# A change to a kernel

A Trainium2 kernel in raw Bass. Each change is traced through the code before it is run; then its result is given, and at the end why.

## The inputs

From the reference program:

~~~python
kernel_name = 'mk_cond_seq_d4_seqx_r2_28f49e'
~~~

The reference program's inputs, by name, type and shape:

~~~text
x: float32 [8, 512, 512]
cond_2048: float32 [8, 1024]
cond_1024: float32 [8, 512]
mask_BxS_ik0: int32 [8, 512]
mask_BxSx1_fk1: float32 [8, 512, 1]
mask_BxS_ff1: float32 [8, 512]
L0_cond_norm_scale: float32 [512]
L0_cond_norm_bias: float32 [512]
L0_cond_Wq: float32 [512, 512]
L0_cond_bq: float32 [512]
L0_cond_Wk: float32 [512, 512]
L0_cond_bk: float32 [512]
L0_cond_Wv: float32 [512, 512]
L0_cond_bv: float32 [512]
L0_cond_film_emb_W: float32 [1024, 1024]
L0_cond_film_emb_b: float32 [1024]
L0_cond_film_norm_scale: float32 [512]
L0_cond_film_norm_bias: float32 [512]
L0_cond_film_out_W: float32 [512, 512]
L0_cond_film_out_b: float32 [512]
L1_cond_ln_w: float32 [512]
L1_cond_ln_b: float32 [512]
L1_cond_Wq: float32 [512, 512]
L1_cond_bq: float32 [512]
L1_cond_Wk: float32 [512, 512]
L1_cond_bk: float32 [512]
L1_cond_Wv: float32 [512, 512]
L1_cond_bv: float32 [512]
L1_cond_W_emb: float32 [1024, 1024]
L1_cond_b_emb: float32 [1024]
L1_cond_ln2_w: float32 [512]
L1_cond_ln2_b: float32 [512]
L1_cond_W_out: float32 [512, 512]
L1_cond_b_out: float32 [512]
L2_cond_norm_w: float32 [512]
L2_cond_norm_b: float32 [512]
L2_cond_q_w: float32 [512, 512]
L2_cond_q_b: float32 [512]
L2_cond_k_w: float32 [512, 512]
L2_cond_k_b: float32 [512]
L2_cond_v_w: float32 [512, 512]
L2_cond_v_b: float32 [512]
L2_cond_emb_w: float32 [1024, 1024]
L2_cond_emb_b: float32 [1024]
L2_cond_sb_norm_w: float32 [512]
L2_cond_sb_norm_b: float32 [512]
L2_cond_out_w: float32 [512, 512]
L2_cond_out_b: float32 [512]
L3_cond_norm1_g: float32 [512]
L3_cond_norm1_b: float32 [512]
L3_cond_norm2_g: float32 [512]
L3_cond_norm2_b: float32 [512]
L3_cond_Wx: float32 [1024, 512]
L3_cond_bx: float32 [1024]
L3_cond_Wz: float32 [1024, 512]
L3_cond_bz: float32 [1024]
L3_cond_Wf: float32 [512, 1024]
L3_cond_bf: float32 [512]
L3_cond_Wada: float32 [1536, 1024]
L3_cond_bada: float32 [1536]
L3_cond_Wc1: float32 [1024, 1024]
L3_cond_bc1: float32 [1024]
L3_cond_Wc2: float32 [1024, 1024]
L3_cond_bc2: float32 [1024]
L3_cond_Wdbc1: float32 [96, 1024]
L3_cond_Wdt1: float32 [1024, 64]
L3_cond_bdt1: float32 [1024]
L3_cond_Alog1: float32 [1024, 16]
L3_cond_Dp1: float32 [1024]
L3_cond_Wdbc2: float32 [96, 1024]
L3_cond_Wdt2: float32 [1024, 64]
L3_cond_bdt2: float32 [1024]
L3_cond_Alog2: float32 [1024, 16]
L3_cond_Dp2: float32 [1024]
~~~

## The kernel

This version passes the check below. Parts that the changes do not touch are left out, as marked.

~~~python
import concourse.bass as bass
from concourse import mybir
from contextlib import ExitStack
F32 = mybir.dt.float32
I32 = mybir.dt.int32
ALU = mybir.AluOpType
ACT = mybir.ActivationFunctionType
AX = mybir.AxisListType
P = 128
B = 8
T = 512
D = 512
E = 1024
N = 16
R = 64
TT = T // P
DT = D // P
# ... lines 18 to 21 left out
NW, NB, BQ, BK, FS, FH, N2W, N2B = range(8)
G2, B2, BX, BC, BZ, BDT, DPC = 0, 4, 8, 16, 32, 40, 56
class Stages:
    def __init__(self, plan):
        self.plan, self.first, self.by, self.per = plan, {}, [], {}
        for name, n, engine in plan:
            self.first[name] = len(self.by)
            self.by += [engine] * n
        for engine in set(self.by):
# ... lines 31 to 34 left out
    def drained(self, b, name, k=0):
        at = self.first[name] + k
        engine = self.by[at]
        return engine, (b + 1) * self.per[engine] + self.by[: at + 1].count(engine)
    def before(self, b, name, k, ring):
        at = self.first[name] + k - ring
        if at >= 0:
            engine = self.by[at]
            return engine, (b + 1) * self.per[engine] + self.by[: at + 1].count(engine)
        engine = self.by[at + self.n]
        return engine, b * self.per[engine] + self.by[: at + self.n + 1].count(engine)
def absent(stages, eng, semaphore, by, b, first, n=1):
    plan = stages.plan
    at = [i[0] for i in plan].index(first)
    count = lambda part: sum(k for _, k, engine in part if by in ("pe", engine))
    if not count(plan[at:at + n]):
        return
    before = (b + 1) * count(plan) + count(plan[:at])
# ... lines 53 to 65 left out
def prologue(nc, sems, d, mod_all, banks, ahead):
    PIECES, LAG = 9, 5
    with ExitStack() as ctx:
        sb = lambda n, s, t=F32: ctx.enter_context(nc.sbuf_tensor("pro_" + n, s, t))
        sem = lambda n: sems.take("pro_" + n)
        ident, x, xn, w_qk = ahead["ident"], ahead["x"], ahead["xn"], ahead["w"][0:2]
# ... lines 72 to 86 left out
        rows = [sb(f"rows{i}", [P, 512]) for i in range(2)]
# ... lines 88 to 110 left out
        with nc.Block() as block:
# ... lines 112 to 168 left out
            def _(pe):
# ... lines 170 to 206 left out
                def bias(s, h):
# ... lines 208 to 265 left out
            def _(dve):
# ... lines 267 to 276 left out
                col = lambda l, v: cols[:, l, v * DT:(v + 1) * DT].unsqueeze(2).broadcast_to([P, DT, B])
                def modulation(i):
# ... lines 279 to 286 left out
                    gain, shift = mod_all["gain"][:, l, :, :], mod_all["shift"][:, l, :, :]
# ... lines 288 to 344 left out
def attention_layer(nc, sems, d, mod_all, banks, layer, x_in, x_out, ahead):
    H = (16, 8, 16)[layer]
    dh = D // H
# ... lines 348 to 358 left out
        return banks[(4 if name in ("V", "YT", "K", "Q") else 0) + k]
    pre = f"l{layer}_"
    HG = 4
    NG = H // HG
    UNITS = TT * H
    with ExitStack() as ctx:
        sb = lambda n, s, t=F32: ctx.enter_context(nc.sbuf_tensor(pre + n, s, t))
        sem = lambda n: sems.take(pre + n)
        w, ident, xn = ahead["w"], ahead["ident"], ahead["xn"]
        cols = sb("cols", [P, 8 * DT])
        rows = sb("rows", [P, 3, D])
# ... lines 370 to 377 left out
        xn_t = sb("xn_t", [P, DT, T])
        k_t = sb("k_t", [P, DT, T])
        v_tm = sb("v_tm", [P, TT, D])
        q_t = sb("q_t", [P, DT, T])
# ... lines 382 to 391 left out
        if linear:
# ... lines 393 to 395 left out
            h_t = sb("h_t", [P, DT, T])
            attn = sb("attn", [P, DT, P])
        else:
            prob = sb("prob", [P, 2 * HG, T])
            prob_t = sb("prob_t", [P, 2, HG, TT, T])
            y_t = sb("y_t", [P, DT, T])
            y, h_t = prob[:, 0:TT, :], prob[:, TT:2 * TT, :]
# ... lines 403 to 421 left out
        pt_full, pt_ready, pv_done, y_drained = sem("pt_full"), sem("pt_ready"), sem("pv_done"), sem("y_drained")
        x_turned, x_moved, k_turned, k_moved = sem("x_turned"), sem("x_moved"), sem("k_turned"), sem("k_moved")
        xn_t_ready = sem("xn_t_ready")
        def wait_bank(pe, b, name, k):
            if linear:
                engine, count = st.before(b, name, k, 8)
# ... lines 428 to 438 left out
        def wait_drained(b, name, k):
            engine, count = st.drained(b, name, k)
            return drained[engine], count
# ... lines 442 to 504 left out
        def attention_act(act, b):
            def exps(g):
                for i in range(HG):
                    u = g * HG + i
                    act.wait_ge(s_drained, b * UNITS + u + 1)
                    h = (g // TT) * HG + i
                    act.activation(prob[:, u % (2 * HG), :], prob[:, u % (2 * HG), :], ACT.Exp, scale=-1.0,
                                   bias=s_max[:, u:u + 1],
                                   accum_out=q_sum[:, g % TT, h:h + 1]).then_inc(p_ready, 1)
# ... lines 514 to 553 left out
        with nc.Block() as block:
            @block.sync
            def _(sp):
# ... lines 557 to 561 left out
                sp.dma_start(mask_in[0][:, :], d[f"mask{layer}"][0].broadcast_to([P, T])).then_inc(mask_loaded[0], 16)
                sp.dma_start(rows[:, :, :].rearrange("p r n -> p (r n)"),
                             d["att_rows"][layer:layer + 1, :].broadcast_to([P, 3 * D])).then_inc(const_loaded, 16)
                sp.dma_start(block_mask[:, :], d["block_masks"][:, 1 if dh == 64 else 0, :]).then_inc(const_loaded, 16)
                sp.dma_start(keep_in[:, :], d[f"mask{layer}_t"]).then_inc(const_loaded, 16)
                def load(b, j):
                    sp.dma_start(x[j][:, :, :], x_in[b].rearrange("(t p) n -> p t n", p=P)).then_inc(x_loaded[j], 16)
                    sp.dma_start(mask_in[j][:, :], d[f"mask{layer}"][b].broadcast_to([P, T])).then_inc(mask_loaded[j], 16)
# ... lines 570 to 666 left out
            def _(act):
                act.wait_ge(cols_loaded, 16)
                col = lambda v, k: cols[:, v * DT + k:v * DT + k + 1]
# ... lines 670 to 677 left out
                def next_norms(b):
# ... lines 679 to 681 left out
                    for k in range(DT):
                        act.activation(xn_t[:, k, :].rearrange("p (t i r) -> p t i r", t=TT, i=4),
                                       xn[:, k, :].rearrange("p (i t r) -> p t i r", t=TT, i=4), ACT.Identity,
                                       scale=col(NW, k), bias=col(NB, k)).then_inc(xn_t_ready, 1)
                def next_k(b):
                    for k in range(DT):
                        drain(b, "K", k, k_t[:, k, :], ACT.Identity, bias=col(BK, k))
                def next_q(b):
                    for k in range(DT):
                        drain(b, "Q", k, q_t[:, k, :], ACT.Identity, bias=col(BQ, k))
# ... lines 692 to 699 left out
                def body(b, pair, j, last):
                    if linear:
# ... lines 702 to 705 left out
                        for k in range(DT):
                            drain(b, "TQ", k, q_t[:, k, :], ACT.Copy)
# ... lines 708 to 713 left out
                    for k in range(DT):
                        drain(b, "TY", k, h_t[:, k, :], ACT.Silu,
                              scale=mod_all["gain"][:, layer, k, bass.ds(b, 1)],
                              bias=mod_all["shift"][:, layer, k, bass.ds(b, 1)])
# ... lines 718 to 798 left out
            def _(dve):
# ... lines 800 to 805 left out
                col = lambda v, k: cols[:, v * DT + k:v * DT + k + 1]
                def norm_stats(b, src, out, agg, stats_sem, agg_sem):
                    for t in range(TT):
                        dve.bn_stats(out[:, t, :], src[:, t, :]).then_inc(stats_sem, 1)
# ... lines 810 to 930 left out
                if layer == 0:
# ... lines 932 to 941 left out
def softmax_layer(nc, sems, d, mod_all, banks, x_in, x_out, ahead):
    layer, H = 2, 16
    dh = D // H
    HG = 4
    GROUPS = (H // HG) * TT
# ... lines 947 to 953 stand in the diff
        around = [("YT", b - 1), ("T", b + 1), ("K", b + 1), ("Q", b + 1), ("TY", b - 1), ("V", b + 1), ("O", b - 1)]
        mine = [(name, c, k) for name, c in around for k in range(4)]
        for i, part in enumerate(mine):
            if 0 <= part[1] < B:
                at = 2 + i * 2 * (GROUPS - 1) // len(mine)
                slots.setdefault((b * GROUPS + at // 2, at % 2), []).append(part)
                order.append(part)
    order += [(name, B - 1, k) for name in ("YT", "TY", "O") for k in range(4)]
    silu_at = {}
    for (step, h), parts in slots.items():
        for name, b, k in parts:
            if name == "TY" and k == 3:
                silu_at[step + h, 1 - h] = b
# ... lines 967 to 972 stand in the diff
    with ExitStack() as ctx:
        sb = lambda n, s: ctx.enter_context(nc.sbuf_tensor("l2_" + n, s, F32))
        sem = lambda n: sems.take("l2_" + n)
        two = range(2)
        w, ident, x, xn, xs = ahead["w"], ahead["ident"], ahead["x"], ahead["xn"], ahead["xs"]
        cols = sb("cols", [P, 8 * DT])
        rows = sb("rows", [P, 2, D])
# ... lines 980 to 983 left out
        mask_add = [sb(f"mask_add{j}", [P, T]) for j in two]
        out, x_stored = ahead["out"], ahead["x_stored"]
        xn_t = sb("xn_t", [P, DT, T])
        k_t = [sb(f"k_t{j}", [P, DT, T]) for j in two]
        q_t = [sb(f"q_t{j}", [P, DT, T]) for j in two]
        v_tm = [sb(f"v_tm{j}", [P, TT, D]) for j in two]
        prob, prob_b = sb("prob", [P, 2 * HP, T]), sb("prob_b", [P, 2 * HP, T])
        prob_t = sb("prob_t", [P, PT_RING, HP, TT * P])
        prob_bt = sb("prob_bt", [P, PB_RING, 4, HP, P])
        y_t = sb("y_t", [P, DT, T])
        y, h_t = ahead["w_mod"][0][:, 0:TT, :], ahead["w_mod"][0][:, TT:ET, :]
        s_max, s_max_b = sb("s_max", [P, 2 * HP]), sb("s_max_b", [P, 2 * HP])
        q_sum = [sb(f"q_sum{j}", [P, TT, H]) for j in two]
# ... lines 997 to 1004 left out
        x_loaded, mask_loaded, ada_loaded = sem("x_loaded"), sem("mask_loaded"), sem("ada_loaded")
        xs_normed, xs_scaled, xs_ready = sem("xs_normed"), sem("xs_scaled"), sem("xs_ready")
        stored_ahead = layer * B // 2 * 16 + 16
# ... lines 1008 to 1014 stand in the diff
        y_stats_ready, y_mv_ready, y_var_ready = sem("y_stats"), sem("y_mv"), sem("y_var")
        y_rstd_ready, yn_ready, q_sum_ready, out_ready = sem("y_rstd"), sem("yn"), sem("q_sum"), sem("out_ready")
        silu_ready = sem("silu_ready")
        def blocks_of(step):
            home = xs if step < (B - 1) * GROUPS else w[0]
            half = home[:, step % 2 * 2:step % 2 * 2 + 2, :].rearrange("p a n -> p (a n)")
            return half.rearrange("p (j u n) -> p j u n", j=4, u=HP)
        def wait_drained(eng, name, b, k):
            engine, count = drained_count(place[name, b, k])
            eng.wait_ge(drained[engine], count)
        with nc.Block() as block:
            @block.sync
            def _(sp):
                sp.dma_start(cols[:, :], d["att_cols"][:, layer, :]).then_inc(cols_loaded, 16)
# ... lines 1029 to 1031 left out
                sp.dma_start(w[2][:, :, :], d["att_w"][layer, 2].rearrange("(k p) n -> p k n", p=P)
                             ).then_inc(w_ready[2], 16)
                sp.dma_start(rows[:, :, :].rearrange("p r n -> p (r n)"),
                             d["att_rows"][layer:layer + 1, D:3 * D].broadcast_to([P, 2 * D])).then_inc(const_loaded, 16)
# ... lines 1036 to 1040 left out
                def load_residual(b):
                    sp.dma_start(out[b % 2][:, :, :], x_in[b].rearrange("(t p) n -> p t n", p=P)).then_inc(res_loaded, 16)
                def store(b):
                    sp.wait_ge(out_ready, (b + 1) * TT)
# ... lines 1045 to 1062 stand in the diff
                load(1)
                load_residual(0)
                sp.dma_start(w[3][:, :, :], d["att_w"][layer, 3].rearrange("(k p) n -> p k n", p=P)
                             ).then_inc(w_ready[3], 16)
                load_residual(1)
                for step in range(LEAD):
                    move(step)
                for step in range(STEPS):
# ... lines 1071 to 1076 stand in the diff
                    if g == 1 and b >= 2:
                        store(b - 2)
                    if g == 2 and b + 2 < B:
# ... lines 1080 to 1095 left out
            def _(pool):
# ... lines 1097 to 1106 left out
                def biased(b):
                    pool.wait_ge(res_loaded, (b + 1) * 16)
# ... lines 1109 to 1127 left out
            def _(act):
                act.wait_ge(cols_loaded, 16)
                col = lambda v, k: cols[:, v * DT + k:v * DT + k + 1]
                def drain(name, b, k):
                    if ENGINE[name] != "act":
# ... lines 1133 to 1143 stand in the diff
                    act.activation(h_t[:, :, :], h_t[:, :, :], ACT.Silu).then_inc(silu_ready, DT)
                def exps(step, i):
                    at, b, g = step % 2 * HP + i, step // GROUPS, step % GROUPS
                    h = (g // TT) * HG + i
                    act.wait_ge(s_drained, step * HP + i + 1)
                    act.activation(prob[:, at, :], prob[:, at, :], ACT.Exp, scale=-1.0, bias=s_max[:, at:at + 1],
                                   accum_out=q_sum[b % 2][:, g % TT, h:h + 1]).then_inc(p_ready, 1)
                def exps_b(step, i):
                    at, b, g = step % 2 * HP + i, step // GROUPS, step % GROUPS
                    h = (g // TT) * HG + HP + i
                    act.wait_ge(sb_drained, step * HP + i + 1)
                    act.activation(prob_b[:, at, :], prob_b[:, at, :], ACT.Exp, scale=-1.0, bias=s_max_b[:, at:at + 1],
                                   accum_out=q_sum[b % 2][:, g % TT, h:h + 1]).then_inc(pb_ready, 1)
                def turned(step, i):
# ... lines 1158 to 1164 stand in the diff
                    exps_b(step, 0)
                    exps_b(step, 1)
                exps(0, 0)
                exps(0, 1)
                exps_b(LEAD, 0)
                exps_b(LEAD, 1)
                for step in range(STEPS):
# ... lines 1172 to 1184 stand in the diff
                    for part in slots.get((step, 1), []):
                        drain(*part)
                    if (step, 1) in silu_at:
                        silu(silu_at[step, 1])
                for k in range(4):
                    wait_drained(act, "TY", B - 1, k)
                    act.activation(h_t[:, k, :], h_t[:, k, :], ACT.Silu).then_inc(silu_ready, 1)
            @block.tensor
# ... lines 1193 to 1223 stand in the diff
                        if name == "O" and k == 0:
                            pe.wait_ge(silu_ready, DT * (b + 1))
# ... lines 1226 to 1232 stand in the diff
                    b, g = step // GROUPS, step % GROUPS
                    quad, t = g // TT, g % TT
                    if g == 0 and i % HP == 0:
                        wait_drained(pe, "K", b, DT - 1)
                        wait_drained(pe, "Q", b, DT - 1)
                    if step > 0:
                        pe.wait_ge(drained_of, (step - 1) * HP + i % HP + 1)
                    head = slice(dh * i, dh * (i + 1))
                    pe.matmul(banks_of[i % HP], q_t[b % 2][head, quad, t * P:(t + 1) * P], k_t[b % 2][head, quad, :],
                              start=True, stop=True).then_inc(full_of, 1)
                def scores_a(step):
                    for i in range(HP):
                        scores(step, i, s_banks[0:2], s_full, s_drained)
                def scores_b(step):
                    for i in range(HP, HG):
# ... lines 1248 to 1257 stand in the diff
                    b, g = step // GROUPS, step % GROUPS
                    quad, t = g // TT, g % TT
# ... lines 1260 to 1266 stand in the diff
                        for i in range(HG):
                            h = quad * HG + i
                            turned_p = (prob_t[:, step % PT_RING, i, m * P:(m + 1) * P] if i < HP else
                                        prob_bt[:, step % PB_RING, :, i - HP, m * 32:(m + 1) * 32])
                            last = pe.matmul(v_bank[dh * i:dh * (i + 1), t * P:(t + 1) * P],
                                             v_tm[b % 2][:, m, h * dh:(h + 1) * dh], turned_p,
                                             start=(m == 0), stop=(m == TT - 1))
                    last.then_inc(pv_done, 1)
                for part in order[:start - 4]:
                    filler(*part)
                scores_b(0)
                for part in order[start - 4:start - 2]:
                    filler(*part)
                scores_b(1)
                for part in order[start - 2:start]:
                    filler(*part)
                scores_b(2)
                scores_a(0)
                scores_b(LEAD)
                for step in range(STEPS):
                    if step + 1 < STEPS:
                        scores_a(step + 1)
# ... lines 1289 to 1300 stand in the diff
                        filler(name, B - 1, k)
            @block.vector
            def _(dve):
# ... lines 1304 to 1318 left out
                def normed(b):
                    dve.wait_ge(rstd_ready, b + 1)
                    if b >= 1:
                        dve.wait_ge(f_full, full("T", b - 1, DT - 1))
                    for t in range(TT):
# ... lines 1324 to 1330 stand in the diff
                                          ALU.subtract, ALU.mult).then_inc(xs_normed, 1)
                def front_scaled():
                    dve.wait_ge(ada_loaded, 16)
# ... lines 1334 to 1366 left out
                def inverse_sums(b):
                    dve.wait_ge(p_ready, (b + 1) * GROUPS * HP)
                    dve.wait_ge(pb_ready, (b + 1) * GROUPS * HP)
                    dve.reciprocal(q_sum[b % 2][:, :, :], q_sum[b % 2][:, :, :]).then_inc(q_sum_ready, 1)
                def drain(name, b, k):
                    if ENGINE[name] != "dve":
                        return
                    dve.wait_ge(f_full, full(name, b, k))
# ... lines 1375 to 1396 stand in the diff
                def maxima(step, i):
                    at, b = step % 2 * HP + i, step // GROUPS
                    dve.wait_ge(s_full, step * HP + i + 1)
                    if step >= 2:
                        dve.wait_ge(pt_full, (step - 2) * HP + i + 1)
                    dve.tensor_tensor_reduce(out=prob[:, at, :], in0=s_banks[i], in1=mask_add[b % 2][:, :],
                                             op0=ALU.add, op1=ALU.min, scale=-1.0, scalar=3.0e38,
                                             accum_out=s_max[:, at:at + 1]).then_inc(s_drained, 1)
                def maxima_b(step, i):
                    at, b = step % 2 * HP + i, step // GROUPS
                    dve.wait_ge(sb_full, step * HP + i + 1)
                    if step >= 2:
                        dve.wait_ge(pb_turned, (step - 2) * HP + i + 1)
                    if step % GROUPS == 0 and i == 0:
                        dve.wait_ge(mask_ready, b + 1)
                    dve.tensor_tensor_reduce(out=prob_b[:, at, :], in0=s_banks[HP + i], in1=mask_add[b % 2][:, :],
                                             op0=ALU.add, op1=ALU.min, scale=-1.0, scalar=3.0e38,
                                             accum_out=s_max_b[:, at:at + 1]).then_inc(sb_drained, 1)
# ... lines 1415 to 1421 stand in the diff
                                  prob_b[:, step % 2 * HP + i, :]).then_inc(pb_turned, 1)
                def y_copy(quad):
                    dve.wait_ge(pv_done, (quad + 1) * TT)
                    if quad >= TT:
                        dve.wait_ge(f_full, full("YT", quad // TT - 1, TT - 1))
                    dve.tensor_copy(y_t[:, quad % DT, :], v_bank).then_inc(y_drained, 1)
                mask(0)
                for step in range(LEAD):
# ... lines 1430 to 1434 left out
                    for part in order[start - 4 + 2 * step:start - 2 + 2 * step] if step < 2 else ():
                        drain(*part)
# ... lines 1437 to 1442 left out
                for step in range(STEPS):
# ... lines 1444 to 1458 left out
                    for part in slots.get((step, 0), []):
                        drain(*part)
# ... lines 1461 to 1483 left out
                    for part in slots.get((step, 1), []):
                        drain(*part)
# ... lines 1486 to 1495 left out
def front_layer(nc, sems, d, mod_all, banks, x_in, ahead):
    with ExitStack() as ctx:
        sb = lambda n, s: ctx.enter_context(nc.sbuf_tensor("fr_" + n, s, F32))
        sem = lambda n: sems.take("fr_" + n)
        two = range(2)
        ident = ahead["ident"]
# ... lines 1502 to 1511 left out
        xn = [ahead["xn"], sb("xn1", [P, TT, D])]
        resid = sb("resid", [P, TT, D])
        turned = sb("turned", [P, 4, DT, TT, 32])
        xn_t = [sb(f"xn_t{j}", [P, DT, T]) for j in two]
# ... lines 1516 to 1529 left out
        x_loaded, ada_loaded = [sem(f"x_loaded{j}") for j in two], [sem(f"ada_loaded{j}") for j in two]
        stats_ready, mv_ready, var_ready, rstd_ready = sem("stats"), sem("mv"), sem("var"), sem("rstd")
        stats2_ready, mv2_ready, var2_ready, rstd2_ready = sem("stats2"), sem("mv2"), sem("var2"), sem("rstd2")
        norm_ready, scale_ready, xs_ready, xn_ready = sem("norm"), sem("scale"), sem("xs"), sem("xn")
# ... lines 1534 to 1540 left out
        with nc.Block() as block:
            @block.sync
            def _(sp):
# ... lines 1544 to 1550 left out
                for s in range(2):
                    sp.dma_start(w_dlt[:, :, s, :], fused[:, s, :, 0:R]).then_inc(w_dbc_loaded, 16)
                for s in range(2):
                    sp.dma_start(w_bc[:, :, s, :], fused[:, s, :, R:R + 2 * N]).then_inc(w_dbc_loaded, 16)
# ... lines 1555 to 1565 left out
                for b in range(B):
                    if b == B - 1:
# ... lines 1568 to 1571 left out
                        for i in range(2):
                            sp.dma_start(scan["dlt"][0][i * R:(i + 1) * R, :], d["dlt_d"][0, 0]).then_inc(scan["dlt_loaded"], 16)
# ... lines 1574 to 1576 left out
                        sp.dma_start(scan["xn_t"].rearrange("p k n -> p (k n)"), d["xn_d"][0]).then_inc(scan["xn_loaded"], 16)
# ... lines 1578 to 1589 left out
                    if b >= 1:
                        sp.wait_ge(c_ready, b)
                        sp.dma_start(d["c_d"][b - 1].rearrange("s n t -> (s n) t"), c_t[:, :]).then_inc(c_stored, 16)
                    sp.wait_ge(dlt_drained, b + 1)
                    sp.dma_start(d["dlt_d"][b].rearrange("s r t -> (s r) t"), dlt[:, :]).then_inc(dlt_stored, 16)
# ... lines 1595 to 1598 left out
                    for h in range(parts):
                        if h == 3:
                            sp.wait_ge(c_ready, B)
                            sp.dma_start(d["c_d"][B - 1].rearrange("s n t -> (s n) t"), c_t[:, :]).then_inc(c_stored, 16)
# ... lines 1603 to 1612 left out
            def _(pool):
# ... lines 1614 to 1620 left out
                def residual(b):
                    rows = lambda row: row.unsqueeze(1).broadcast_to([P, TT, D])
# ... lines 1623 to 1645 left out
            def _(act):
# ... lines 1647 to 1654 left out
                def c_rows(b):
# ... lines 1656 to 1658 left out
                    act.activation(c_t[:, :], banks[3][0:2 * N, :], ACT.Copy).then_inc(c_ready, 1)
                def scaled(b):
# ... lines 1661 to 1663 left out
                    for k in range(DT):
                        act.activation(xn_t[b % 2][:, k, :].rearrange("p (t i r) -> p t i r", t=TT, i=4),
                                       xn[b % 2][:, k, :].rearrange("p (i t r) -> p t i r", t=TT, i=4), ACT.Identity,
                                       scale=cols[:, G2 + k:G2 + k + 1], bias=cols[:, B2 + k:B2 + k + 1]
                                       ).then_inc(t_drained, 1)
                for k in range(DT):
                    act.wait_ge(t_full, k + 1)
                    act.activation(xn_t[0][:, k, :], banks[k % 2], ACT.Identity, scale=cols[:, G2 + k:G2 + k + 1],
                                   bias=cols[:, B2 + k:B2 + k + 1]).then_inc(t_drained, 1)
# ... lines 1673 to 1805 left out
def scan_layer(nc, sems, d, mod_all, wide, x_out, first):
# ... lines 1807 to 1813 left out
    with ExitStack() as ctx:
        sb = lambda n, s: ctx.enter_context(nc.sbuf_tensor("sc_" + n, s, F32))
        sem = lambda n: sems.take("sc_" + n)
        two = range(2)
        ident, half, wdt, neg_a = (first[n] for n in ("ident", "half", "wdt", "neg_a"))
# ... lines 1819 to 1823 left out
        xn_t, w_z, dlt = first["xn_t"], first["w_z"], first["dlt"]
# ... lines 1825 to 1859 left out
        with nc.Block() as block:
# ... lines 1861 to 1997 left out
            def _(act):
# ... lines 1999 to 2001 left out
                def softplus(slot):
# ... lines 2003 to 2010 left out
                    act.activation(soft[:, :], soft[:, :], ACT.Exp, scale=-1.0, bias=cap[:, :]).then_inc(soft_ready, 1)
                def softplus_end(slot):
                    act.wait_ge(soft_ready, 3 * slot + 2)
                    act.activation(soft[:, :], soft[:, :], ACT.Ln, bias=1.0).then_inc(soft_ready, 1)
                def direct(slot):
                    b, s, m = where(slot)
                    if s == 0:
# ... lines 2018 to 2020 left out
                        act.activation(y_sum[b % 2][:, m, :], z_bank, ACT.Identity, scale=cols[:, DPC + m:DPC + m + 1],
                                       bias=dp_bias[:, m:m + 1]).then_inc(z_direct, 1)
# ... lines 2023 to 2028 left out
                def exchange(slot):
                    act.wait_ge(decay_ready, 16 * slot + 2)
                    for g in range(2):
                        act.activation(delta_x[g * 64:(g + 1) * 64, :], delta[slot % 2][(1 - g) * 64:(2 - g) * 64, :],
                                       ACT.Copy).then_inc(exchanged, 1)
                    act.wait_ge(exchanged, 2 * (slot + 1))
                def half_output(piece):
# ... lines 2036 to 2038 left out
                    act.activation(o_part[:, :], z_bank[:, 0:256], ACT.Copy).then_inc(o_halved, 1)
# ... lines 2040 to 2045 left out
                act.activation(flat, flat, ACT.Copy, scale=-1.0).then_inc(const_ready, 1)
# ... lines 2047 to 2051 left out
                for chunk in range(CHUNKS + AHEAD):
# ... lines 2053 to 2062 left out
                    if chunk < CHUNKS:
# ... lines 2064 to 2070 left out
                        for i in range(2):
# ... lines 2072 to 2075 left out
                            act.activation(decay[step % DECAYS][:, :], of[:, :], ACT.Exp,
                                           scale=neg_a[:, s, m, n:n + 1]).then_inc(decay_ready, 1)
# ... lines 2078 to 2082 left out
            def _(pe):
                pe.wait_ge(const_loaded, 3 * 16)
                def dt_product(slot):
# ... lines 2086 to 2091 left out
                    for g in range(2):
                        half_of = slice(g * 64, (g + 1) * 64)
                        pe.matmul(s_bank[half_of, :], wdt[i * R:(i + 1) * R, s, m // 2, half_of],
                                  dlt[r % 2][i * R:(i + 1) * R, :], start=True, stop=True).then_inc(dl_full, 1)
                def z_product(slot, ks):
                    b, s, m = where(slot)
                    if 0 in ks:
# ... lines 2099 to 2104 left out
                        part = slot - 18
                        if part >= 0 and part % 2 == 0:
                            pe.wait_ge(o_halved, part // 2 + 1)
                        if part >= 0 and part % 2 == 1:
                            pe.wait_ge(o_drained, part // 2 + 1)
# ... lines 2110 to 2118 left out
                def inputs(chunk):
# ... lines 2120 to 2127 left out
                    for k in range(4):
                        for i in range(2):
                            rows = slice(i * 64, (i + 1) * 64)
# ... lines 2131 to 2138 left out
                def sums(quad, h):
# ... lines 2140 to 2144 left out
                    for i in range(2):
                        n = 2 * i + h
                        for g in range(2):
                            to = (g + i) % 2
                            ins = pe.matmul(acc[i][to * 64:(to + 1) * 64, :], half[g * 64:(g + 1) * 64, :],
                                            state[quad % STATES][g * 64:(g + 1) * 64, n, :],
                                            start=(q == 0 and h == 0), stop=(q == 3 and h == 1))
                            if h == 1:
                                ins.then_inc(summed, 1)
# ... lines 2154 to 2283 left out
def program(nc, d, out):
    with ExitStack() as ctx:
        wide = [ctx.enter_context(nc.psum_tensor(f"wide{i}", [P, 1024], F32)) for i in range(4)]
        banks = [wide[i // 2][:, (i % 2) * 512:(i % 2 + 1) * 512] for i in range(8)]
        sb = lambda n, s: ctx.enter_context(nc.sbuf_tensor(n, s, F32))
        mod_all = {"gain": sb("gain", [P, 3, DT, B]), "shift": sb("shift", [P, 3, DT, B]),
                   "ssm_cols": sb("ssm_cols", [P, 72]), "bzc": sb("bzc", [P, 16])}
        d = dict(d)
# ... lines 2292 to 2298 stand in the diff
            @block.sync
            def _(sp):
                sp.dma_start(mod_all["ssm_cols"][:, :], d["ssm_cols"]).then_inc(cols_loaded, 16)
# ... lines 2302 to 2306 left out
        first = {"ident": sb("ident", [P, P]), "half": sb("half", [P, 64]), "wdt": sb("wdt", [P, 2, ET // 2, P]),
                 "neg_a": sb("neg_a", [P, 2, ET, N]), "b_tm": sb("b_tm0", [P, 4, N]), "xn_t": set_0[:, 0:DT, :],
# ... lines 2309 to 2311 left out
        with ExitStack() as shared:
            held = lambda n, s: shared.enter_context(nc.sbuf_tensor("ahead_" + n, s, F32))
            pairs = [held("xn_wq", [P, ET, 512]), held("x_wk", [P, ET, 512])]
            ahead = {"ident": first["ident"], "xn": pairs[0][:, 0:TT, :], "x": pairs[1][:, 0:TT, :],
                     "w": [p[:, TT:ET, :] for p in pairs], "w_mod": [set_0] + pairs, "scan": first,
                     "x_stored": [flag(f"x_stored{j}") for j in range(2)]}
            prologue(nc, sems, d, mod_all, banks, ahead)
# ... lines 2319 to 2322 left out
            attention_layer(nc, sems, d, mod_all, banks, 0, d["x"], d["x1"], ahead)
            sems.clear()
            attention_layer(nc, sems, d, mod_all, banks, 1, d["x1"], d["x2"], ahead)
            sems.clear()
            softmax_layer(nc, sems, d, mod_all, banks, d["x2"], d["x3"], ahead)
            sems.clear()
            front_layer(nc, sems, d, mod_all, banks, d["x3"], ahead)
            sems.clear()
        scan_layer(nc, sems, d, mod_all, wide, out, first)
def kernel(**inputs):
# ... lines 2333 to 2336 left out
    col = lambda a: a.reshape(-1, P).T
# ... lines 2338 to 2396 left out
~~~

## The check

Each version is built for the chip and then run in the instruction-level simulator with its race detector on. The run must end, and the outputs must be finite and agree with the reference within bounds. A version can fail by a data race, a semaphore race, a deadlock, NaN or inf, wrong values, a read of memory that it has not written, or a refusal by the build. The simulator fills memory that was never written with NaN and refuses most reads of bytes that still belong to an earlier tile.

## Change 1, to the kernel above

~~~diff
--- before.py
+++ after.py
@@ -947,7 +947,7 @@
     STEPS = B * GROUPS
     PT_RING, PB_RING, LEAD, HP = 2, 3, 3, HG // 2
     ENGINE = {"YT": "dve", "T": "act", "K": "act", "TY": "dve", "Q": "act", "O": "dve", "V": "dve"}
-    s_banks, t_banks, v_bank, f_bank = banks[0:4], banks[4:6], banks[6], banks[7]
+    s_banks, t_bank, v_bank, f_banks = banks[0:4], banks[4], banks[5], banks[6:8]
     order = [(name, 0, k) for name in ("T", "K", "Q", "V") for k in range(4)]
     start, slots = len(order), {}
     for b in range(B):
@@ -967,6 +967,8 @@
     place = {part: i for i, part in enumerate(order)}
     def full(name, b, k):
         return place[name, b, k] + 1
+    def f_bank(name, b, k):
+        return f_banks[place[name, b, k] % 2]
     def drained_count(at):
         engine = ENGINE[order[at][0]]
         return engine, sum(ENGINE[p[0]] == engine for p in order[:at + 1])
@@ -1008,7 +1010,8 @@
         f_full, drained = sem("f_full"), {"act": sem("f_act"), "dve": sem("f_dve")}
         s_full, s_drained, p_ready, pt_full = sem("s_full"), sem("s_drained"), sem("p_ready"), sem("pt_full")
         sb_full, sb_drained, pb_ready, pb_turned = sem("sb_full"), sem("sb_drained"), sem("pb_ready"), sem("pb_turned")
-        pt_ready, pb_stored, pb_loaded, res_loaded = sem("pt_ready"), sem("pb_stored"), sem("pb_loaded"), sem("res_loaded")
+        pt_ready, res_loaded = sem("pt_ready"), sem("res_loaded")
+        pb_stored, pb_loaded = [sem(f"pb_stored{j}") for j in two], [sem(f"pb_loaded{j}") for j in two]
         pv_done, y_drained = sem("pv_done"), sem("y_drained")
         mask_ready, stats_ready, mv_ready, var_ready = sem("mask_ready"), sem("stats"), sem("mv"), sem("var")
         rstd_ready, xn_ready, xb_ready, v_ready = sem("rstd"), sem("xn"), sem("xb"), sem("v_ready")
@@ -1045,18 +1048,24 @@
                     sp.dma_start(x_out[b].rearrange("(t p) n -> p t n", p=P), out[b % 2][:, :, :]
                                  ).then_inc(x_stored[b % 2], 16)
                 def move(step):
-                    blocks, moved = blocks_of(step), d["p_d"][step % 2]
                     sp.wait_ge(pb_turned, HP * (step + 1))
+                    if step >= 3:
+                        sp.wait_ge(pb_loaded[(step - 3) % 2], 64 * ((step - 3) // 2 + 1))
+                    sp.dma_start(d["p_d"][step % 3], blocks_of(step).rearrange("p j u n -> p (j u n)")
+                                 ).then_inc(pb_stored[step % 2], 16)
+                    if step >= 1:
+                        move_back(step - 1)
+                def move_back(step):
+                    moved = d["p_d"][step % 3]
+                    sp.wait_ge(pb_stored[step % 2], 16 * (step // 2 + 1))
                     if step >= 2:
-                        sp.wait_ge(pb_loaded, 64 * (step - 1))
-                    sp.dma_start(moved, blocks.rearrange("p j u n -> p (j u n)")).then_inc(pb_stored, 16)
-                    sp.wait_ge(pb_stored, 16 * (step + 1))
+                        sp.wait_ge(pb_loaded[step % 2], 64 * (step // 2))
                     if step >= PB_RING:
                         sp.wait_ge(pv_done, step - PB_RING + 1)
                     for j in range(4):
                         sp.dma_start(prob_bt[j * 32:(j + 1) * 32, step % PB_RING, :, :, :].rearrange("c i u n -> c i (u n)"),
                                      moved[:, j * 256:(j + 1) * 256].rearrange("(i c) x -> c i x", i=4)
-                                     ).then_inc(pb_loaded, 16)
+                                     ).then_inc(pb_loaded[step % 2], 16)
                 load_mask(0)
                 for j in range(2):
                     sp.wait_ge(x_stored[j], stored_ahead)
@@ -1071,6 +1080,8 @@
                     b, g = step // GROUPS, step % GROUPS
                     if step + LEAD < STEPS:
                         move(step + LEAD)
+                    if step + LEAD == STEPS:
+                        move_back(STEPS - 1)
                     if g == 0 and b + 1 < B:
                         sp.wait_ge(mask_ready, b + 1)
                         load_mask(b + 1)
@@ -1133,11 +1144,11 @@
                         return
                     act.wait_ge(f_full, full(name, b, k))
                     if name == "T":
-                        ins = act.activation(xn_t[:, k, :], f_bank, ACT.Identity, scale=col(NW, k), bias=col(NB, k))
+                        ins = act.activation(xn_t[:, k, :], f_bank(name, b, k), ACT.Identity, scale=col(NW, k), bias=col(NB, k))
                     elif name == "K":
-                        ins = act.activation(k_t[b % 2][:, k, :], f_bank, ACT.Identity, bias=col(BK, k))
+                        ins = act.activation(k_t[b % 2][:, k, :], f_bank(name, b, k), ACT.Identity, bias=col(BK, k))
                     else:
-                        ins = act.activation(q_t[b % 2][:, k, :], f_bank, ACT.Identity, bias=col(BQ, k))
+                        ins = act.activation(q_t[b % 2][:, k, :], f_bank(name, b, k), ACT.Identity, bias=col(BQ, k))
                     ins.then_inc(drained["act"], 1)
                 def silu(b):
                     wait_drained(act, "TY", b, DT - 1)
@@ -1158,7 +1169,7 @@
                     act.wait_ge(pt_full, step * HP + i + 1)
                     if step >= PT_RING:
                         act.wait_ge(pv_done, step - PT_RING + 1)
-                    act.activation(prob_t[:, step % PT_RING, i, :], t_banks[i], ACT.Copy).then_inc(pt_ready, 1)
+                    act.activation(prob_t[:, step % PT_RING, i, :], t_bank, ACT.Copy).then_inc(pt_ready, 1)
                 for part in order[:start]:
                     drain(*part)
                 for step in range(LEAD):
@@ -1172,13 +1183,13 @@
                     if step + 1 < STEPS:
                         exps(step + 1, 0)
                     turned(step, 0)
-                    if step + 1 < STEPS:
-                        exps(step + 1, 1)
                     for part in slots.get((step, 0), []):
                         drain(*part)
                     if (step, 0) in silu_at:
                         silu(silu_at[step, 0])
                     turned(step, 1)
+                    if step + 1 < STEPS:
+                        exps(step + 1, 1)
                     if step + 1 + LEAD < STEPS:
                         exps_b(step + 1 + LEAD, 0)
                         exps_b(step + 1 + LEAD, 1)
@@ -1193,31 +1204,32 @@
             def _(pe):
                 wq, wk, wv, wo = w
                 def filler(name, b, k):
-                    at = place[name, b, k]
-                    if at >= 1:
-                        engine, count = drained_count(at - 1)
+                    at, bank = place[name, b, k], f_bank(name, b, k)
+                    if at >= 2:
+                        engine, count = drained_count(at - 2)
                         pe.wait_ge(drained[engine], count)
                     if name == "YT":
                         if k == 0:
                             pe.wait_ge(y_drained, (b + 1) * DT)
                         for i in range(4):
-                            last = pe.transpose(f_bank[:, i * P:(i + 1) * P], y_t[:, i, k * P:(k + 1) * P], ident[:, :])
+                            last = pe.transpose(bank[:, i * P:(i + 1) * P], y_t[:, i, k * P:(k + 1) * P], ident[:, :])
                     elif name == "T":
                         if k == 0:
                             pe.wait_ge(xn_ready, (b + 1) * TT)
                         for i in range(4):
-                            last = pe.transpose(f_bank[:, i * P:(i + 1) * P], xn[:, i, k * P:(k + 1) * P], ident[:, :])
+                            last = pe.transpose(bank[:, i * P:(i + 1) * P], xn[:, i, k * P:(k + 1) * P], ident[:, :])
                     elif name == "TY":
                         if k == 0:
                             pe.wait_ge(yn_ready, (b + 1) * TT)
                         for i in range(4):
-                            last = pe.transpose(f_bank[:, i * P:(i + 1) * P], y[:, i, k * P:(k + 1) * P], ident[:, :])
+                            last = pe.transpose(bank[:, i * P:(i + 1) * P], y[:, i, k * P:(k + 1) * P], ident[:, :])
                     elif name in ("K", "Q"):
                         weight = wk if name == "K" else wq
+                        wait_drained(pe, "T", b, DT - 1)
                         if b == 0:
                             pe.wait_ge(w_ready[1 if name == "K" else 0], 16)
                         for i in range(DT):
-                            last = pe.matmul(f_bank, weight[:, i, k * P:(k + 1) * P], xn_t[:, i, :],
+                            last = pe.matmul(bank, weight[:, i, k * P:(k + 1) * P], xn_t[:, i, :],
                                              start=(i == 0), stop=(i == DT - 1))
                     else:
                         src, weight = (xn_t, wv) if name == "V" else (h_t, wo)
@@ -1226,7 +1238,7 @@
                         if b == 0:
                             pe.wait_ge(w_ready[2 if name == "V" else 3], 16)
                         for i in range(DT):
-                            last = pe.matmul(f_bank, src[:, i, k * P:(k + 1) * P], weight[:, i, :],
+                            last = pe.matmul(bank, src[:, i, k * P:(k + 1) * P], weight[:, i, :],
                                              start=(i == 0), stop=(i == DT - 1))
                     last.then_inc(f_full, 1)
                 def scores(step, i, banks_of, full_of, drained_of):
@@ -1248,10 +1260,10 @@
                         scores(step, i, s_banks[2:4], sb_full, sb_drained)
                 def turn(step, i):
                     pe.wait_ge(p_ready, step * HP + i + 1)
-                    if step >= 1:
-                        pe.wait_ge(pt_ready, (step - 1) * HP + i + 1)
+                    if step * HP + i >= 1:
+                        pe.wait_ge(pt_ready, step * HP + i)
                     for m in range(TT):
-                        last = pe.transpose(t_banks[i][:, m * P:(m + 1) * P],
+                        last = pe.transpose(t_bank[:, m * P:(m + 1) * P],
                                             prob[:, step % 2 * HP + i, m * P:(m + 1) * P], ident[:, :])
                     last.then_inc(pt_full, 1)
                 def values(step):
@@ -1260,7 +1272,7 @@
                     if g == 0:
                         pe.wait_ge(v_ready, (b + 1) * TT)
                     pe.wait_ge(pt_ready, HP * (step + 1))
-                    pe.wait_ge(pb_loaded, 64 * (step + 1))
+                    pe.wait_ge(pb_loaded[step % 2], 64 * (step // 2 + 1))
                     if t == 0 and step >= TT:
                         pe.wait_ge(y_drained, step // TT)
                     for m in range(TT):
@@ -1289,12 +1301,13 @@
                     if step + 1 + LEAD < STEPS:
                         scores_b(step + 1 + LEAD)
                     turn(step, 0)
+                    for part in slots.get((step, 0), []):
+                        filler(*part)
                     turn(step, 1)
                     if step >= 1:
                         values(step - 1)
-                    for h in range(2):
-                        for part in slots.get((step, h), []):
-                            filler(*part)
+                    for part in slots.get((step, 1), []):
+                        filler(*part)
                 values(STEPS - 1)
                 for name in ("YT", "TY", "O"):
                     for k in range(4):
@@ -1324,7 +1337,8 @@
                         dve.tensor_scalar(xn[:, t, :], x[:, t, :], mv[:, t, 0:1], rstd[:, t:t + 1],
                                           ALU.subtract, ALU.mult).then_inc(xn_ready, 1)
                 def front_normed():
-                    dve.wait_ge(pb_stored, 16 * (B - 1) * GROUPS)
+                    for j in two:
+                        dve.wait_ge(pb_stored[j], 8 * (B - 1) * GROUPS)
                     dve.wait_ge(rstd_ready, B + 1)
                     for t in range(TT):
                         dve.tensor_scalar(xs[:, t, :], x[:, t, :], mv[:, t, 0:1], rstd[:, t:t + 1],
@@ -1375,22 +1389,22 @@
                     if name == "YT":
                         dve.wait_ge(q_sum_ready, b + 1)
                         dve.tensor_tensor(y[:, k, :].rearrange("p (h e) -> p h e", e=dh),
-                                          f_bank.rearrange("p (h e) -> p h e", e=dh),
+                                          f_bank(name, b, k).rearrange("p (h e) -> p h e", e=dh),
                                           q_sum[b % 2][:, k, :].unsqueeze(2).broadcast_to([P, H, dh]), ALU.mult
                                           ).then_inc(drained["dve"], 1)
                     elif name == "V":
-                        dve.tensor_tensor(v_tm[b % 2][:, k, :], f_bank, rows[:, 0, :], ALU.add
+                        dve.tensor_tensor(v_tm[b % 2][:, k, :], f_bank(name, b, k), rows[:, 0, :], ALU.add
                                           ).then_inc(drained["dve"], 1)
                         wait_drained(dve, "V", b, k)
                         dve.tensor_scalar(v_tm[b % 2][:, k, :], v_tm[b % 2][:, k, :],
                                           keep[:, b * TT + k:b * TT + k + 1], None, ALU.mult).then_inc(v_ready, 1)
                     elif name == "TY":
-                        dve.tensor_scalar(h_t[:, k, :], f_bank, mod_all["gain"][:, layer, k, b:b + 1],
+                        dve.tensor_scalar(h_t[:, k, :], f_bank(name, b, k), mod_all["gain"][:, layer, k, b:b + 1],
                                           mod_all["shift"][:, layer, k, b:b + 1], ALU.mult, ALU.add
                                           ).then_inc(drained["dve"], 1)
                     else:
                         dve.wait_ge(xb_ready, b + 1)
-                        dve.tensor_tensor(out[b % 2][:, k, :], f_bank, out[b % 2][:, k, :], ALU.add
+                        dve.tensor_tensor(out[b % 2][:, k, :], f_bank(name, b, k), out[b % 2][:, k, :], ALU.add
                                           ).then_inc(drained["dve"], 1)
                         wait_drained(dve, "O", b, k)
                         dve.sem_inc(out_ready, 1)
@@ -1415,7 +1429,7 @@
                 def turn_b(step, i):
                     dve.wait_ge(pb_ready, step * HP + i + 1)
                     if step >= 2:
-                        dve.wait_ge(pb_stored, 16 * (step - 1))
+                        dve.wait_ge(pb_stored[step % 2], 16 * (step // 2))
                     if step == (B - 1) * GROUPS:
                         dve.wait_ge(f_full, full("Q", B - 1, DT - 1))
                     dve.transpose(blocks_of(step)[:, :, i, :].rearrange("p j (k r) -> p k j r", r=32),
@@ -2292,7 +2306,7 @@
         for name, shape in (("wz_tiles", [2 * ET, P, D]), ("wdbc_d", [P, 2 * DT * 96]), ("dbc_bias_d", [1, 192]),
                             ("ada_d", [B, 3 * D]), ("x1", [B, T, D]), ("x2", [B, T, D]), ("x3", [B, T, D]),
                             ("resid_d", [B, T, D]), ("xn_d", [B, P, DT * T]), ("mx_d", [B, ET, P, T]),
-                            ("p_d", [2, P, 1024]), ("dlt_d", [B, 2, R, T]), ("c_d", [B, 2, N, T]), ("b_d", [B, T, 2 * N])):
+                            ("p_d", [3, P, 1024]), ("dlt_d", [B, 2, R, T]), ("c_d", [B, 2, N, T]), ("b_d", [B, T, 2 * N])):
             d[name] = nc.dram_tensor(name, shape, F32, kind="Internal").ap()
         cols_loaded = ctx.enter_context(nc.semaphore("cols_loaded"))
         with nc.Block() as block:
~~~

### Trace

1. The hunks in order.
 - Banks: `t_banks` (4, 5) becomes `t_bank` (4), `v_bank` moves from 6 to 5, and `f_bank` (7) becomes `f_banks` (6, 7). The function `f_bank(name, b, k)` chooses by `place % 2`.
 - Semaphores: `pb_stored` and `pb_loaded` become pairs indexed by step parity.
 - SP: `move` stores into `p_d[step % 3]` and defers the loads one step, in `move_back`; a final `move_back(STEPS - 1)` is added.
 - ACT: drains take the new bank, `turned` reads `t_bank`, and `exps(step + 1, 1)` moves behind `turned(step, 1)`.
 - PE: `filler` waits for the drain of `at - 2`, and K and Q wait for T. `turn` waits for the previous turn's drain, `values` takes the parity semaphore, and slot-0 fillers move between the two turns.
 - DVE: `front_normed` and `turn_b` take the paired semaphores; drains take the new bank.
 - `p_d` grows from 2 to 3 blocks in DRAM.

2. Bank use. Eight banks of 512 fp32: 0 to 3 scores, 4 turns, 5 values, 6 and 7 fillers. None is named twice. Every printed use of `t_banks` and of the old `f_bank` variable is rewritten. GpSimd cannot reach PSUM, so its left-out code cannot use them.

3. Can a filler overwrite a bank still being read? Place 0 uses bank 6, place 1 bank 7, place 2 bank 6. Filler 2 waits `drained_count(0)`, which is f_act 1. V0 of batch 0 is place 12 (bank 6) and waits place 10, Q2: 11 on f_act. V2 (place 14) waits V0: 1 on f_dve. A drain of `at - 1` reads the other bank, so PE and reader never share one. ACT draining `at - 2` and DVE draining `at` cannot meet either, because filler `at` was held until that drain. The Trainium skill's PSUM page makes any two-engine meeting on one bank and quadrant an error; these waits exclude it.

4. What did the old `at - 1` wait supply beyond the bank? K0 reads all of `xn_t`, and K0's own bank wait covers only T2. The added `wait_drained(pe, "T", b, DT - 1)` covers T3. V follows K in PE order, so it inherits this. TY waits `yn_ready`, O waits `silu_ready`, and YT waits `y_drained`. In the other direction, ACT's T drain for b+1 overwrites `xn_t` only after its `f_full`. Matmuls complete in program order by the TensorE page, so V(b) has finished reading. The same argument covers `h_t` between O(b-1) and TY(b).

5. One turn bank. `turn(0,0)` has no wait on pt_ready, `turn(0,1)` waits pt_ready 1, `turn(1,0)` waits 2, and `turn(127,1)` waits 255. `turned` runs in the order (0,0), (0,1), (1,0), each after its own pt_full. So writer and reader alternate strictly.

6. Does the new ACT order starve PE? `turn(step,1)` needs p_ready 2·step+2, from `exps(step,1)`, which ends ACT's preceding step (or comes before the loop for step 0). ACT's `turned(step,1)` needs `turn(step,1)`, which sits after slot-0 fillers. Running `at = 2 + i*30//28` for i = 0..27 gives distinct values, 2 to 30, so a slot holds at most one part of a batch. A slot-0 filler's `at - 2` is therefore in step-1 or earlier. K0 at (5,0) needs T3, which ACT drains at (4,1). O0 falls at (13,1), and its silu at (11,1). These close.

7. YT0 at step 16b+1, slot 0 now stands ahead of `turn(step,1)` and waits `y_drained` 4b. That needs `values(16b-1)`, issued at PE step 16b, then `y_copy`. On DVE, `y_copy` must already precede that YT0 drain. T0 at (3,0) similarly waits `xn_ready`. The exact DVE places of `y_copy`, `normed` and `turn_b` are left out. The printed DVE waits reach earlier turns: `maxima(step + 1, i)` asks for turn(step-1,i). A `turn_b(step + 4)` placed ahead of `y_copy` or `normed` could close a cycle, and no printed line shows one.

8. Could `inverse_sums(b)` stall on the moved exps? It needs `exps(16b+15,1)`, now at the end of ACT step 16b+14. The filler in PE's way at (14,0) is O1, which waits V3's drain from (13,0). No dependence on the sums appears.

9. DMA by hand. `move(0)` stores to p_d[0], pb_stored[0] = 16. `move(1)` stores to p_d[1], and `move_back(0)` waits pb_stored[0] ≥ 16 and issues four loads, pb_loaded[0] = 64. `move(2)` stores to p_d[2] and loads step 1. `move(3)` waits pb_loaded[0] ≥ 64, so load 0 has left p_d[0]. It stores, then `move_back(2)` waits stored[0] ≥ 32, loaded[0] ≥ 64.
 Middle, step 50: wait loaded[1] ≥ 64·24 = 1536, and steps 1..47 of odd parity are 24 loads. Load 49 comes only after this store, so it cannot fill the count.
 Last: at SP step 124, `move(127)` loads 126; at 125 the test `step + LEAD == STEPS` loads 127.

10. Can a wait be met by the wrong DMA? Store step+2 is issued after `move_back(step)` has waited out store step. Loads of step wait all earlier loads of that parity by `64 * (step // 2)`. The DMA page's hazard of two in-flight transfers filling one count is thus kept out; the four loads of one step are awaited together at the full 64. `prob_bt[step % 3]` is held by pv_done step-2, so `values(step-3)` is done.

11. Does deferral deadlock? `values(v)` at PE step v+1 now needs `turn_b(v+1)`, which needs `exps_b(v+1)` from ACT step v-3. `move_back(127)` needs pv_done 125, from PE step 125. No cycle.

12. `turn_b(step)` waits 16·(step//2) on its parity: step 2 gives 16 (store 0), step 113 gives 896 (store 111). `front_normed` waits 8·112 = 896 on each, the 56 stores per parity below step 112. Those numbers match exactly.

13. Space and names. SBUF is unchanged; DRAM grows by 512 KiB. Two more semaphores come from `sems.take`, whose body is left out.

14. Weighing. No race or unpaired count was found. The riskiest new access is the K/Q read of `xn_t` under the looser bank wait, closed by `wait_drained(pe, "T", b, DT - 1)`. The remaining doubt is a cycle through left-out DVE order with slot-0 fillers ahead of `turn(step, 1)`. The forecast is a pass.

Verdict before the run: it passes the check (chance of passing: 84 in 100).

### Result

The version passed the check. It also gave the right result on a Trainium2 chip.

## Why change 1 passed

A near version failed with a data race:

~~~text
RaceCondition: Single-core race (core 0)
WRITE(p_d) without proper synchronization with prior op READ(p_d) that updates l2_pb_loaded0 to 16, but this WRITE only waited on l2_pb_loaded0 >= 0 since its last clear or decrement (96 increments before that are not counted). Both are SDMA packets (numbered per (queue, engine) ring, over the whole run, in the order their producers registered them): prior is packets on HWDGE queue of SP (qSPDynamicHW) engines 0,1,2,3,4,5,6,7,8,9,10,11,12,13,14,15 (#585 on engine 0); current is packets on HWDGE queue of SP (qSPDynamicHW) engines 0,1,2,3,4,5,6,7,8,9,10,11,12,13,14,15 (#594 on engine 0): the two [cut]
[cut]
~~~

From that version to this one:

~~~diff
--- before.py
+++ after.py
@@ -1050,4 +1050,6 @@
                 def move(step):
                     sp.wait_ge(pb_turned, HP * (step + 1))
+                    if step >= 3:
+                        sp.wait_ge(pb_loaded[(step - 3) % 2], 64 * ((step - 3) // 2 + 1))
                     sp.dma_start(d["p_d"][step % 3], blocks_of(step).rearrange("p j u n -> p (j u n)")
                                  ).then_inc(pb_stored[step % 2], 16)
~~~

The place most easily broken is reuse of the three `p_d` blocks, because `move(step)` now stores before `move_back(step - 1)` and four loads of `p_d[step % 3]` may still be reading.

The line that holds it is `sp.wait_ge(pb_loaded[(step - 3) % 2], 64 * ((step - 3) // 2 + 1))`. For `move(3)` it waits `pb_loaded[0]` ≥ 64, all four loads of step 0. The load of step 2 uses the same semaphore but is issued only after that store, so it cannot fill the count.

The near version differs only by this wait. There `move(3)` stores to `p_d[0]` having waited nothing on `pb_loaded[0]`: `move_back(0)` and `move_back(1)` skip their `step >= 2` test, and `move_back(2)` waits after the store. The message fits: WRITE(p_d) against READ(p_d) that takes `l2_pb_loaded0` to 16, waited only "≥ 0", likely the store of step 3 against the first load of step 0.

Both sit on SP's queue. The deciding rule is the DMA skill page's: nothing orders DMAs across the 16 engines, so here the full completion count is what orders the store after the loads. The near version on a chip: not run.

The trace in hindsight. The forecast was right. Step 9 decided it: it ran `move(3)`, found "waits pb_loaded[0] ≥ 64, so load 0 has left p_d[0]", and checked step 50 at 64·24 = 1536. Steps 10 and 12 recount correctly too, including 8·112 = 896 for each parity.

Steps 6 and 8 have one slip: they put `exps(step + 1, 1)` at the end of an ACT step, but the two `exps_b` calls, the slot-1 drains and a possible `silu` follow it there. The conclusions stand, because `turn(step, 1)` and `inverse_sums` wait on `p_ready`, which does not depend on what follows. No other false step was found.

Step 14 ranked the `xn_t` read as riskiest; the near version's run points at the `p_d` reuse of step 9.

Step 7 rested on left-out DVE order, and step 13 on the unseen body of `sems.take`. The pass settles both for the simulator, and the right result on a Trainium2 chip shows that run ended correctly.

To carry over. When a change splits a store and its loads so that the next store is issued before the earlier loads are awaited, check that each store to a ring block waits for the full count of the loads that last read that block. Being on the same DMA queue does not supply that order across the 16 engines.
